# Separate closing step for layer 1 of the two-layer recurrence: the final candidate and gate sums, the final output and the last store

A Trainium2 kernel in raw Bass, reviewed for correctness before it was run.

## The reference

~~~python
import numpy as np
import jax
import jax.numpy as jnp
def _softmax(x, axis=-1):
    return jax.nn.softmax(x, axis=axis)
def _gelu(x):
    return jax.nn.gelu(x, approximate=True)
def _silu(x):
    return jax.nn.silu(x)
def _sigmoid(x):
    return jax.nn.sigmoid(x)
def _layernorm(x, axis=-1, eps=1e-05):
    m = jnp.mean(x, axis=axis, keepdims=True)
    v = jnp.var(x, axis=axis, keepdims=True)
    return (x - m) / jnp.sqrt(v + eps)
def _scatter_add(tgt, idx, src, axis=0):
    return tgt.at[idx].add(src)
def _segment_sum(src, seg, n):
    return jax.ops.segment_sum(src, seg, n)
kernel_name = 'mk_cond_resid_d2_seqx_r8_c2f0b0'
def setup_inputs(seed: int=0):
    np.random.seed(seed)
    _w = jnp.asarray
    def _rec_inputs():
        import jax
        import jax.numpy as jnp
        _rk = jax.random.key(seed)
        x = -0.000125 + 0.9999 * jax.random.normal(jax.random.fold_in(_rk, 1), (32, 128, 128), jnp.float32)
        _lenS = 128 - jax.random.randint(jax.random.fold_in(_rk, 7), (32,), 0, max(1, 128 // 4) + 1, jnp.int32)
        _lenS2 = 128 - jax.random.randint(jax.random.fold_in(_rk, 8), (32,), 0, max(1, 128 // 4) + 1, jnp.int32)
        cond_1024 = -0.00493535 + 1.00056 * jax.random.normal(jax.random.fold_in(_rk, 11), (32, 128), jnp.float32)
        return (x, cond_1024)
    x, cond_1024 = _rec_inputs()
    def _L0_cond_setup():
        import jax, jax.numpy as jnp
        import numpy as np
        import math
        N, T, D, H = (64, 64, 128, 128)
        key = jax.random.key(seed)
        k1, k2, k3, k4 = jax.random.split(key, 4)
        x = jax.random.normal(k1, (N, T, D), dtype=jnp.float32)
        h0 = jax.random.normal(k2, (N, H), dtype=jnp.float32)
        Wx = jax.random.normal(k3, (D, 4 * H), dtype=jnp.float32) / math.sqrt(D)
        Wh = jax.random.normal(k4, (H, 4 * H), dtype=jnp.float32) / math.sqrt(H)
        b = jnp.zeros((4 * H,), dtype=jnp.float32)
        return {'x': x, 'h0': h0, 'Wx': Wx, 'Wh': Wh, 'b': b}
    _L0_cond_all = _L0_cond_setup()
    _L0_cond_in = {k: v for k, v in _L0_cond_all.items() if k in ('Wx', 'Wh', 'b')}
    del _L0_cond_all
    def _L1_cond_setup():
        import jax, jax.numpy as jnp
        from jax import lax
        import numpy as np
        B, T, U = (64, 64, 128)
        key = jax.random.key(seed)
        k1, k2, k3 = jax.random.split(key, 3)
        x = jax.random.normal(k1, (B, T, U), dtype=jnp.float32)
        h0 = jax.random.normal(k2, (B, U), dtype=jnp.float32)
        limit = float(np.sqrt(6.0 / (2 * U + 2 * U)))
        weight = jax.random.uniform(k3, (2 * U, 2 * U), minval=-limit, maxval=limit, dtype=jnp.float32)
        bias = jnp.zeros((2 * U,), dtype=jnp.float32)
        return {'x': x, 'h0': h0, 'weight': weight, 'bias': bias}
    _L1_cond_all = _L1_cond_setup()
    _L1_cond_in = {k: v for k, v in _L1_cond_all.items() if k in ('weight', 'bias')}
    del _L1_cond_all
    return {'x': x, 'cond_1024': cond_1024, 'L0_cond_Wx': _L0_cond_in['Wx'], 'L0_cond_Wh': _L0_cond_in['Wh'], 'L0_cond_b': _L0_cond_in['b'], 'L1_cond_weight': _L1_cond_in['weight'], 'L1_cond_bias': _L1_cond_in['bias']}
def reference(x, cond_1024, L0_cond_Wx, L0_cond_Wh, L0_cond_b, L1_cond_weight, L1_cond_bias):
    import jax
    import jax.numpy as jnp
    def _L0_cond_ref(x, h0, Wx, Wh, b):
        import jax, jax.numpy as jnp
        import numpy as np
        import math
        N, T, D, H = (64, 64, 128, 128)
        Hdim = h0.shape[1]
        xW = jnp.einsum('ntd,dg->ntg', x, Wx) + b
        def step(carry, xw_t):
            prev_h, prev_c = carry
            a = xw_t + prev_h @ Wh
            i = jax.nn.sigmoid(a[:, :Hdim])
            f = jax.nn.sigmoid(a[:, Hdim:2 * Hdim])
            o = jax.nn.sigmoid(a[:, 2 * Hdim:3 * Hdim])
            g = jnp.tanh(a[:, 3 * Hdim:])
            next_c = f * prev_c + i * g
            next_h = o * jnp.tanh(next_c)
            return ((next_h, next_c), next_h)
        c0 = jnp.zeros_like(h0)
        _, hs = jax.lax.scan(step, (h0, c0), jnp.swapaxes(xW, 0, 1))
        return jnp.swapaxes(hs, 0, 1)
    def _L1_cond_ref(x, h0, weight, bias):
        import jax, jax.numpy as jnp
        from jax import lax
        import numpy as np
        B, T, U = (64, 64, 128)
        units = h0.shape[-1]
        def step(h, xt):
            cell_inputs = jnp.concatenate([xt, h], axis=-1)
            m = cell_inputs @ weight + bias
            g_act = m[:, :units]
            c_act = m[:, units:]
            c = jnp.tanh(c_act)
            g = jax.nn.sigmoid(g_act + 1.0)
            h_new = g * h + (1.0 - g) * c
            return (h_new, h_new)
        xs = jnp.swapaxes(x, 0, 1)
        _, ys = lax.scan(step, h0, xs)
        return jnp.swapaxes(ys, 0, 1)
    x = x + _L0_cond_ref(x, cond_1024, L0_cond_Wx, L0_cond_Wh, L0_cond_b)
    x = x + _L1_cond_ref(x, cond_1024, L1_cond_weight, L1_cond_bias)
    return x
_drawn_inputs = setup_inputs
def setup_inputs(seed=0):
    import zlib
    import numpy as np
    out = dict(_drawn_inputs(seed))
    spreads = {'L0_cond_b': (0.0, 0.1), 'L1_cond_bias': (0.0, 0.1)}
    factors = {}
    for name, (base, spread) in spreads.items():
        noise = np.random.default_rng([zlib.crc32(name.encode()), seed]).standard_normal(out[name].shape)
        drawn = base * np.exp(spread * noise) if base else spread * noise
        out[name] = jnp.asarray(drawn.astype(out[name].dtype))
    for name, factor in factors.items():
        out[name] = (out[name] * factor).astype(out[name].dtype)
    return out
~~~

## The kernel before

This version passed the check below.

~~~python
import concourse.bass as bass
from concourse import mybir
from contextlib import ExitStack
F32 = mybir.dt.float32
F16 = mybir.dt.float16
BF16 = mybir.dt.bfloat16
ALU = mybir.AluOpType
ACT = mybir.ActivationFunctionType
P = 128
N = 32
T = 128
GS = 8
HS = 4
HALVES = T // HS
BODY = 16
SLOTS = BODY // HS
CHUNKS = SLOTS + 2
RING = 8
PARTS = 4
QUADRANT = 32
ONE_ROW = 3 * QUADRANT
GATE_F, GATE_I, GATE_G, GATE_O = range(4)
NG = 4
BEGIN = (1, 3, 5, 7)
LIFT = 64.0
FP16_MAX = 65504.0
WARM = 15
def two_layer_recurrence(nc, xt, h_first, wx, wh, b, w1, out_t):
    xt_h = xt.rearrange("d (g c) -> g d c", g=HALVES)
    out_h = out_t.rearrange("d (g c) -> g d c", g=HALVES)
    ctx = ExitStack()
    with ctx:
        def sb(name, shape, dt=F32):
            return ctx.enter_context(nc.sbuf_tensor(name, shape, dt))
        def bank(name):
            return ctx.enter_context(nc.psum_tensor(name, [P, 512], F32))
        def sem(name):
            return ctx.enter_context(nc.semaphore(name))
        wx_s = sb("wx_s", [P, NG * P])
        wh_raw = sb("wh_raw", [P, NG * P])
        wh_rest = sb("wh_rest", [P, 3 * P])
        wh_third = sb("wh_third", [P, 3 * P], BF16)
        wh_scaled = sb("wh_scaled", [P, 3 * P])
        wh_fp16 = sb("wh_fp16", [P, 3 * P], F16)
        w1_raw = sb("w1_raw", [P, 2, 2 * P])
        w1x_gate = sb("w1x_gate", [P, P])
        w1x_scaled = sb("w1x_scaled", [P, 2 * P])
        w1x_rest = sb("w1x_rest", [P, 2 * P])
        w1x_third = sb("w1x_third", [P, 2 * P], BF16)
        w1x_fp16 = sb("w1x_fp16", [P, 2 * P], F16)
        w1h_scaled = sb("w1h_scaled", [P, 2 * P])
        w1h_rest = sb("w1h_rest", [P, 2 * P])
        w1h_third = sb("w1h_third", [P, 2 * P], BF16)
        bias_rows = sb("bias_rows", [NG + 2, P])
        bias_rest = sb("bias_rest", [NG + 2, P])
        bias_lhs = sb("bias_lhs", [P, P], BF16)
        pick_sum = sb("pick_sum", [P, NG + 2])
        pick = sb("pick", [P, NG + 2], BF16)
        ident = sb("ident", [P, P])
        blank = sb("blank", [P, SLOTS])
        xT = sb("xT", [P, CHUNKS * HS * N])
        condT = sb("condT", [P, N])
        cond_half = sb("cond_half", [P, N])
        hT = sb("hT", [P, RING, N])
        h_high = sb("h_high", [P, PARTS, N], F16)
        h_low = sb("h_low", [P, PARTS, N], F16)
        scan_add = sb("scan_add", [P, N, 2])
        cell_kept = sb("cell_kept", [P, N])
        out_gate = sb("out_gate", [P, N])
        acts1 = sb("acts1", [P, 3, RING, N])
        pair1 = sb("pair1", [P, 2, N])
        u_rest = sb("u_rest", [P, 2, N])
        u_low = sb("u_low", [P, 2, N], BF16)
        x1T = sb("x1T", [P, RING, N])
        outT = sb("outT", [P, SLOTS, HS * N])
        gate_banks = [bank(f"gate_{name}") for name in "figo"]
        cell_bank, act_bank = bank("cell_bank"), bank("act_bank")
        cell = cell_bank[:, 0:2 * N].rearrange("p (n two) -> p n two", two=2)
        tanh_c = act_bank[:, 0:N]
        spare = GS * N
        forget = gate_banks[GATE_F][:, spare:spare + N]
        scan_mul = act_bank[:, N:3 * N].rearrange("p (n two) -> p n two", two=2)
        a1 = [bank(f"a1_{i}") for i in range(2)]
        x_in = [sem(f"x_in{i}") for i in range(CHUNKS)]
        ahead_used = sem("ahead_used")
        cond_in, wx_in, wh_in, w1_in = sem("cond_in"), sem("wx_in"), sem("wh_in"), sem("w1_in")
        b_in = sem("b_in")
        out_free = [sem(f"out_free{i}") for i in range(SLOTS)]
        ident_zero, ident_ready = sem("ident_zero"), sem("ident_ready")
        pick_step, pick_ready, bias_ready = sem("pick_step"), sem("pick_ready"), sem("bias_ready")
        zeros_ready = sem("zeros_ready")
        wh_split, wh_scaled_ready, fp16_ready = sem("wh_split"), sem("wh_scaled_ready"), sem("fp16_ready")
        half_ready = sem("half_ready")
        w1_gate_ready, w1_scaled, w1_split = [sem(f"w1_{n}") for n in ("gate_ready", "scaled", "split")]
        f_summed, i_summed, g_summed, o_summed = [sem(f"{n}_summed") for n in "figo"]
        o_ready = sem("o_ready")
        f_ready, tanh_c_ready, cell_ready = sem("f_ready"), sem("tanh_c_ready"), sem("cell_ready")
        scan_in_ready = sem("scan_in_ready")
        high_ready, h_ready, low_ready = sem("high_ready"), sem("h_ready"), sem("low_ready")
        a1_summed, acts1_ready = sem("a1_summed"), sem("acts1_ready")
        pair1_ready = sem("pair1_ready")
        u_ready, u_rest_ready, u_low_ready = sem("u_ready"), sem("u_rest_ready"), sem("u_low_ready")
        x1_ready, out_ready = sem("x1_ready"), sem("out_ready")
        block = ctx.enter_context(nc.Block())
        def upper(ap):
            return ap.bitcast(BF16).rearrange("p (n two) -> p n two", two=2)[:, :, 1]
        def parts_of(scaled, rest, third, q):
            columns = slice(q * P, (q + 1) * P)
            return upper(scaled[:, columns]), upper(rest[:, columns]), third[:, columns]
        def u_of(j):
            return acts1[:, 1, j % RING, :]
        def gate_step(q, j):
            k = (j - BEGIN[q]) % GS
            return gate_banks[q][:, k * N:(k + 1) * N]
        def a1_step(j):
            o = (j % GS) * 2 * N
            return a1[j // GS % 2][:, o:o + 2 * N]
        def schedule(body):
            for s0 in range(0, T, BODY):
                body(s0, s0 == 0, s0 == T - BODY)
        @block.gpsimd
        def _(pool):
            nc.gpsimd.memset(ident[:, :], 0.0).then_inc(ident_zero, 1)
            pool.wait_ge(ident_zero, 1)
            nc.gpsimd.affine_select(out=ident[:, :], in_=ident[:, :], compare_op=ALU.not_equal, fill=1.0,
                                    base=0, pattern=[[-1, P]], channel_multiplier=1).then_inc(ident_ready, 1)
            pool.wait_ge(cond_in, 16)
            nc.gpsimd.tensor_scalar(cond_half[:, :], condT[:, :], 0.5, None, ALU.mult).then_inc(half_ready, 1)
            nc.gpsimd.tensor_scalar(u_of(RING - 1), condT[:, :], 2.0, None, ALU.mult).then_inc(u_ready, 1)
            pool.wait_ge(w1_scaled, 1)
            nc.gpsimd.tensor_tensor(w1x_rest[:, :], w1x_scaled[:, :], upper(w1x_scaled[:, :]),
                                    ALU.subtract).then_inc(w1_split, 1)
            pool.wait_ge(w1_split, 1)
            nc.gpsimd.tensor_tensor(w1x_third[:, :], w1x_rest[:, :], upper(w1x_rest[:, :]),
                                    ALU.subtract).then_inc(w1_split, 1)
            pool.wait_ge(w1_scaled, 2)
            nc.gpsimd.tensor_tensor(w1h_rest[:, :], w1h_scaled[:, :], upper(w1h_scaled[:, :]),
                                    ALU.subtract).then_inc(w1_split, 1)
            pool.wait_ge(w1_split, 3)
            nc.gpsimd.tensor_tensor(w1h_third[:, :], w1h_rest[:, :], upper(w1h_rest[:, :]),
                                    ALU.subtract).then_inc(w1_split, 1)
        @block.sync
        def _(sp):
            def load_x(h, chunk):
                sp.dma_start(xT[:, chunk * HS * N:(chunk + 1) * HS * N], xt_h[h]).then_inc(x_in[chunk], 16)
            def store(h, slot):
                sp.wait_ge(out_ready, h + 1)
                sp.dma_start(out_h[h], outT[:, slot, :]).then_inc(out_free[slot], 16)
            sp.dma_start(wx_s[:, :], wx).then_inc(wx_in, 16)
            load_x(0, 0)
            sp.dma_start(condT[:, :], h_first).then_inc(cond_in, 16)
            sp.wait_ge(wx_in, 16)
            load_x(2, 2)
            load_x(3, 3)
            for ahead in range(2):
                load_x(SLOTS + ahead, SLOTS + ahead)
            def body(b, load, load_ahead):
                for c in range(SLOTS):
                    h = SLOTS * b + c
                    if load_ahead and c == SLOTS - 1:
                        sp.wait_ge(ahead_used, b + 1)
                        for ahead in range(2):
                            load_x(SLOTS * (b + 2) + ahead, SLOTS + ahead)
                    if load:
                        sp.wait_ge(x1_ready, h + 1)
                        load_x(h + SLOTS, c)
                    store(h, c)
            body(0, True, True)
            with sp.Fori(1, T // BODY - 2) as b_reg:
                body(b_reg, True, True)
            body(T // BODY - 2, True, False)
            body(T // BODY - 1, False, False)
            for slot in range(SLOTS):
                sp.wait_ge(out_free[slot], 16 * (1 + HALVES // SLOTS))
        @block.tensor
        def _(pe):
            def project0(q, first, steps, begins=True):
                k = (first - BEGIN[q]) % GS
                return nc.tensor.matmul(gate_banks[q][:, k * N:(k + steps) * N], wx_s[:, q * P:(q + 1) * P],
                                        xT[:, first * N:(first + steps) * N], start=begins, stop=False,
                                        skip_group_check=True)
            def bias0(q, first, steps=GS, begins=False):
                k = (first - BEGIN[q]) % GS
                nc.tensor.matmul(gate_banks[q][:, k * N:(k + steps) * N], bias_lhs[:, :],
                                 pick[:, q:q + 1].to_broadcast([P, steps * N]),
                                 start=begins, stop=False, skip_group_check=True)
            def half1(c, half):
                return a1[c][:, half * GS * N:(half + 1) * GS * N].rearrange("p (t g n) -> p t g n", t=HS, g=2)
            def project1(q, c, half, first):
                weights = w1x_gate[:, :] if q == 0 else w1_raw[:, 0, P:2 * P]
                return nc.tensor.matmul(half1(c, half)[:, :, q, :], weights,
                                        xT[:, first * N:(first + HS) * N].rearrange("p (t n) -> p t n", t=HS),
                                        start=q == 0 and half == 0, stop=False, skip_group_check=True)
            def bias1(c, half):
                nc.tensor.matmul(half1(c, half), bias_lhs[:, :],
                                 pick[:, NG:NG + 2].unsqueeze(1).unsqueeze(3).to_broadcast([P, HS, 2, N]),
                                 start=False, stop=False, skip_group_check=True)
            def first_state(q, done):
                nc.tensor.matmul(gate_step(q, 0), wh_raw[:, q * P:(q + 1) * P], condT[:, :],
                                 start=False, stop=True, skip_group_check=True).then_inc(done, 1)
            def forget_sum(j):
                nc.tensor.matmul(gate_step(GATE_F, j), wh_raw[:, GATE_F * P:(GATE_F + 1) * P],
                                 hT[:, (j - 1) % RING, :], start=False, stop=True,
                                 skip_group_check=True).then_inc(f_summed, 1)
            def high(q, j):
                for weights in parts_of(wh_scaled, wh_rest, wh_third, q - 1):
                    nc.tensor.matmul(gate_step(q, j), weights, h_high[:, (j - 1) % PARTS, :],
                                     start=False, stop=False, skip_group_check=True)
            def low(q, j, done):
                nc.tensor.matmul(gate_step(q, j), wh_fp16[:, (q - 1) * P:q * P], h_low[:, (j - 1) % PARTS, :],
                                 start=False, stop=True, skip_group_check=True).then_inc(done, 1)
            def layer1_input(j):
                for q in range(2):
                    to = a1_step(j)[:, q * N:(q + 1) * N]
                    for weights in parts_of(w1x_scaled, w1x_rest, w1x_third, q):
                        nc.tensor.matmul(to, weights, h_high[:, j % PARTS, :],
                                         start=False, stop=False, skip_group_check=True)
                    nc.tensor.matmul(to, w1x_fp16[:, q * P:(q + 1) * P], h_low[:, j % PARTS, :],
                                     start=False, stop=False, skip_group_check=True)
            def layer1_state(j, parts, moving):
                for q in range(2):
                    for weights in parts_of(w1h_scaled, w1h_rest, w1h_third, q)[:parts]:
                        mm = nc.tensor.matmul(a1_step(j)[:, q * N:(q + 1) * N], weights, moving, start=False, stop=parts == 1, skip_group_check=True)
                return mm
            def layer1_high(r, j):
                pe.wait_ge(u_ready, r + 1)
                layer1_state(j, 3, upper(u_of(j - 1)))
            def layer1_first():
                pe.wait_ge(half_ready, 1)
                for q, state in ((0, cond_half), (1, condT)):
                    mm = nc.tensor.matmul(a1_step(0)[:, q * N:(q + 1) * N], w1_raw[:, 1, q * P:(q + 1) * P],
                                          state[:, :], start=False, stop=True, skip_group_check=True)
                mm.then_inc(a1_summed, 1)
            def layer1_rest(r, j):
                pe.wait_ge(u_rest_ready, r)
                layer1_state(j, 2, upper(u_rest[:, (j - 1) % 2, :]))
            def layer1_low(r, j):
                pe.wait_ge(u_low_ready, r)
                layer1_state(j, 1, u_low[:, (j - 1) % 2, :]).then_inc(a1_summed, 1)
            ones = nc.const_aps.tensor(1.0, [P, 1], BF16)
            def warm(c, times):
                for _ in range(times):
                    nc.tensor.matmul(a1[c][:, 0:2 * P], ones.to_broadcast([P, P]),
                                     ones.to_broadcast([P, 2 * P]), start=True, stop=True,
                                     skip_group_check=True)
            warm(1, WARM)
            pe.wait_ge(x_in[0], 16)
            pe.wait_ge(wx_in, 16)
            pe.wait_ge(pick_ready, 1)
            pe.wait_ge(bias_ready, 1)
            project0(GATE_I, 0, 3)
            bias0(GATE_I, 0, 3)
            pe.wait_ge(x_in[1], 16)
            project0(GATE_G, 0, 5)
            bias0(GATE_G, 0, 5)
            pe.wait_ge(wh_in, 16)
            pe.wait_ge(cond_in, 16)
            first_state(GATE_G, g_summed)
            first_state(GATE_I, i_summed)
            project0(GATE_O, 0, 7)
            bias0(GATE_O, 0, 7)
            first_state(GATE_O, o_summed)
            def body(s0, first, last):
                for j in range(BODY):
                    s, m, k = s0 + j, j // GS, j % GS
                    r, l = s - 1, (j - 1) % BODY
                    if not (first and j == 0):
                        pe.wait_ge(h_ready, s)
                        forget_sum(j)
                        if first and j == 1:
                            pe.wait_ge(wh_split, 2)
                        pe.wait_ge(high_ready, s)
                        high(GATE_G, j)
                        if first and j == 1:
                            pe.wait_ge(fp16_ready, 1)
                        pe.wait_ge(low_ready, s)
                        low(GATE_G, j, g_summed)
                        high(GATE_I, j)
                        low(GATE_I, j, i_summed)
                        high(GATE_O, j)
                        low(GATE_O, j, o_summed)
                        if first and j == 1:
                            pe.wait_ge(w1_gate_ready, 1)
                            project1(0, 0, 0, 0)
                            project1(1, 0, 0, 0)
                            bias1(0, 0)
                            pe.wait_ge(w1_scaled, 1)
                            pe.wait_ge(w1_split, 2)
                            pe.wait_ge(fp16_ready, 2)
                            layer1_input(l)
                            layer1_first()
                        else:
                            pe.wait_ge(acts1_ready, s - 1)
                            if first and j == 2:
                                project1(0, 0, 1, HS)
                                bias1(0, 1)
                                pe.wait_ge(w1_split, 4)
                            if first and j == 3:
                                project1(1, 0, 1, HS)
                            layer1_input(l)
                            layer1_high(r, l)
                    ends = last and m == 1
                    next1 = (m + 1) * GS
                    a, b = j + 1, j + HS
                    a_steps, b_steps = (max(min(HS, BODY - t), 0) if ends else HS for t in (a, b))
                    if k == 0:
                        if m == 0:
                            pe.wait_ge(x_in[0], s0 + 16)
                            pe.wait_ge(x_in[1], s0 + 16)
                        if not (first and j == 0):
                            pe.wait_ge(scan_in_ready, 2 * s + 1)
                        project0(GATE_F, a, a_steps)
                    if k == 1:
                        if not ends:
                            pe.wait_ge(x_in[2 if m == 0 else 4], s0 + 16)
                        pe.wait_ge(scan_in_ready, 2 * s + 1)
                        project0(GATE_F, b, b_steps, False)
                    if k == 2:
                        pe.wait_ge(scan_in_ready, 2 * s + 1)
                        project0(GATE_I, a, a_steps)
                    if k == 3:
                        if not ends:
                            pe.wait_ge(x_in[3 if m == 0 else 5], s0 + 16)
                        pe.wait_ge(scan_in_ready, 2 * s + 1)
                        project0(GATE_I, b, b_steps, False)
                    if k == 4:
                        pe.wait_ge(scan_in_ready, 2 * s + 1)
                        project0(GATE_G, a, a_steps)
                    if k == 5 and not ends:
                        pe.wait_ge(scan_in_ready, 2 * s + 1)
                        project0(GATE_G, b, b_steps, False)
                    layer1_runs = not (first and j < 2)
                    bias_steps = BODY - a if ends else GS
                    if k == 6:
                        if first and m == 0:
                            bias1(1, 0)
                        if not ends:
                            bias1(1 - m, 1)
                    if k == 7 and not ends:
                        project1(1, 1 - m, 1, next1 + HS)
                    if layer1_runs:
                        layer1_rest(r, l)
                    if k == 6:
                        pe.wait_ge(o_ready, s + 1)
                        bias0(GATE_O, a, bias_steps, True)
                    if layer1_runs:
                        layer1_low(r, l)
                    if k == 6:
                        project0(GATE_O, a, a_steps, False)
                    if k == 7 and not ends:
                        pe.wait_ge(o_ready, s + 1)
                        mm = project0(GATE_O, b, b_steps, False)
                        if m == 1:
                            mm.then_inc(ahead_used, 1)
                    if k in (0, 2, 4):
                        bias0((GATE_F, GATE_I, GATE_G)[k // 2], a, bias_steps)
                    if first and m == 0:
                        if k in (3, 4):
                            project1(0, 1, k - 3, next1 + (k - 3) * HS)
                    elif k == 2 and not ends:
                        bias1(1 - m, 0)
                    if k in (1, 3, 5) and not ends and not (first and j < 4):
                        project1(k // 4, 1 - m, k // 2 % 2, next1 + k // 2 % 2 * HS)
                    if ends and k not in (0, 2, 4):
                        warm(0, 4 if k in (5, 7) else 2)
            schedule(body)
            pe.wait_ge(acts1_ready, T - 1)
            pe.wait_ge(low_ready, T)
            layer1_input(BODY - 1)
            layer1_high(T - 1, BODY - 1)
            layer1_rest(T - 1, BODY - 1)
            layer1_low(T - 1, BODY - 1)
        @block.scalar
        def _(act):
            act.dma_start(bias_rows[:, :], b).then_inc(b_in, 16)
            act.dma_start(wh_raw[:, :], wh).then_inc(wh_in, 16)
            act.dma_start(xT[:, HS * N:2 * HS * N], xt_h[1]).then_inc(x_in[1], 16)
            act.dma_start(w1_raw[:, :, :], w1.rearrange("(h k) n -> k h n", h=2)).then_inc(w1_in, 16)
            act.wait_ge(zeros_ready, 1)
            nc.scalar.activation(blank[:, 0:1], blank[:, 0:1], ACT.Sigmoid)
            act.wait_ge(wh_in, 16)
            nc.scalar.activation(wh_scaled[:, :], wh_raw[:, P:4 * P], ACT.Copy,
                                 scale=1.0 / LIFT).then_inc(wh_scaled_ready, 1)
            def scale_input(q):
                return nc.scalar.activation(w1x_scaled[:, q * P:(q + 1) * P], w1_raw[:, 0, q * P:(q + 1) * P],
                                            ACT.Copy, scale=0.5 * (q + 1) / LIFT)
            def scale_state(q):
                return nc.scalar.activation(w1h_scaled[:, q * P:(q + 1) * P], w1_raw[:, 1, q * P:(q + 1) * P],
                                            ACT.Copy, scale=0.25 * (q + 1))
            def gate(out, q, j, func):
                return nc.scalar.activation(out, gate_step(q, j), func)
            def gates(s, j, first):
                if not first:
                    act.wait_ge(f_summed, s)
                    gate(forget, GATE_F, j, ACT.Sigmoid).then_inc(f_ready, 1)
                act.wait_ge(g_summed, s + 1)
                gate(scan_add[:, :, 0], GATE_G, j, ACT.Tanh)
                act.wait_ge(i_summed, s + 1)
                gate(scan_mul[:, :, 1], GATE_I, j, ACT.Sigmoid).then_inc(scan_in_ready, 1)
                if first:
                    act.wait_ge(w1_in, 16)
                    scale_input(0)
                    scale_input(1).then_inc(w1_scaled, 1)
                act.wait_ge(o_summed, s + 1)
                gate(out_gate[:, :], GATE_O, j, ACT.Sigmoid).then_inc(o_ready, 1)
            def state(s):
                act.wait_ge(cell_ready, s + 1)
                nc.scalar.activation(tanh_c[:, :], cell[:, :, 1], ACT.Tanh).then_inc(tanh_c_ready, 1)
                nc.scalar.activation(cell_kept[:, :], cell[:, :, 1], ACT.Copy)
            def layer1(r, j):
                i = (j - 1) % RING
                act.wait_ge(a1_summed, r + 1)
                nc.scalar.activation(acts1[:, 0:3:2, i, :], a1_step(j).rearrange("p (g n) -> p g n", g=2),
                                     ACT.Tanh).then_inc(acts1_ready, 1)
            def body(s0, first, last):
                for j in range(BODY):
                    s = s0 + j
                    gates(s, j, first and j == 0)
                    if first and j == 1:
                        scale_state(1).then_inc(w1_scaled, 1)
                    state(s)
                    if first and j == 0:
                        nc.scalar.activation(w1x_gate[:, :], w1_raw[:, 0, 0:P], ACT.Copy,
                                             scale=0.5).then_inc(w1_gate_ready, 1)
                        scale_state(0)
                    if not (first and j == 0):
                        layer1(s - 1, (j - 1) % BODY)
            schedule(body)
            layer1(T - 1, BODY - 1)
        @block.vector
        def _(dve):
            steps = [0]
            def then(ins):
                steps[0] += 1
                ins.then_inc(pick_step, 1)
                dve.wait_ge(pick_step, steps[0])
            for slot in range(SLOTS):
                nc.vector.memset(blank[:, slot:slot + 1], 0.0).then_inc(out_free[slot], 16)
            nc.vector.memset(scan_mul.rearrange("p n two -> p (n two)"), 0.0)
            nc.vector.memset(scan_add[:, :, :].rearrange("p n two -> p (n two)"), 0.0).then_inc(zeros_ready, 1)
            then(nc.vector.memset(bias_lhs[:, :], 0.0))
            nc.vector.memset(bias_lhs[ONE_ROW:P, :], 1.0)
            dve.wait_ge(ident_ready, 1)
            then(nc.vector.tensor_tensor(pick_sum[:, :], ident[:, 0:NG + 2], ident[:, QUADRANT:QUADRANT + NG + 2],
                                         ALU.add))
            then(nc.vector.tensor_tensor(pick_sum[:, :], pick_sum[:, :],
                                         ident[:, 2 * QUADRANT:2 * QUADRANT + NG + 2], ALU.add))
            then(nc.vector.tensor_tensor(pick_sum[:, NG:NG + 1], pick_sum[:, NG:NG + 1],
                                         ident[:, ONE_ROW:ONE_ROW + 1], ALU.add))
            nc.vector.tensor_copy(pick[:, 0:NG], pick_sum[:, 0:NG])
            nc.vector.tensor_scalar(pick[:, NG:NG + 1], pick_sum[:, NG:NG + 1], 0.5, None, ALU.mult)
            nc.vector.tensor_copy(pick[:, NG + 1:NG + 2], pick_sum[:, NG + 1:NG + 2]).then_inc(pick_ready, 1)
            dve.wait_ge(b_in, 16)
            then(nc.vector.tensor_tensor(bias_rest[:, :], bias_rows[:, :], upper(bias_rows[:, :]), ALU.subtract))
            nc.vector.tensor_tensor(bias_lhs[0:NG + 2, :], bias_rest[:, :], upper(bias_rest[:, :]), ALU.subtract)
            nc.vector.tensor_copy(bias_lhs[QUADRANT:QUADRANT + NG + 2, :], upper(bias_rest[:, :]))
            nc.vector.tensor_copy(bias_lhs[2 * QUADRANT:2 * QUADRANT + NG + 2, :],
                                  upper(bias_rows[:, :])).then_inc(bias_ready, 1)
            dve.wait_ge(wh_scaled_ready, 1)
            nc.vector.tensor_tensor(wh_rest[:, :], wh_scaled[:, :], upper(wh_scaled[:, :]),
                                    ALU.subtract).then_inc(wh_split, 1)
            dve.wait_ge(wh_split, 1)
            nc.vector.tensor_tensor(wh_third[:, :], wh_rest[:, :], upper(wh_rest[:, :]),
                                    ALU.subtract).then_inc(wh_split, 1)
            def to_fp16(out, scaled):
                nc.vector.tensor_scalar(out, scaled, FP16_MAX, -FP16_MAX, ALU.min, ALU.max).then_inc(fp16_ready, 1)
            def keep(s):
                dve.wait_ge(f_ready, s)
                nc.vector.tensor_tensor(scan_add[:, :, 1], forget, cell_kept[:, :],
                                        ALU.mult).then_inc(scan_in_ready, 1)
            def scan(s):
                dve.wait_ge(scan_in_ready, 2 * s + 1)
                nc.vector.tensor_tensor_scan(cell[:, :, :].rearrange("p n two -> p (n two)"),
                                             scan_mul.rearrange("p n two -> p (n two)"),
                                             scan_add[:, :, :].rearrange("p n two -> p (n two)"),
                                             0.0, ALU.mult, ALU.add).then_inc(cell_ready, 1)
            def hidden(s, j):
                dve.wait_ge(tanh_c_ready, s + 1)
                nc.vector.tensor_tensor(hT[:, j % RING, :], out_gate[:, :], tanh_c[:, :], ALU.mult).then_inc(h_ready, 1)
                nc.vector.scalar_tensor_tensor(out=h_high[:, j % PARTS, :], in0=out_gate[:, :], scalar=LIFT,
                                               in1=tanh_c[:, :], op0=ALU.mult, op1=ALU.mult).then_inc(high_ready, 1)
            def hidden_low(s, j):
                dve.wait_ge(high_ready, s + 1)
                nc.vector.scalar_tensor_tensor(out=h_low[:, j % PARTS, :], in0=hT[:, j % RING, :], scalar=LIFT,
                                               in1=h_high[:, j % PARTS, :], op0=ALU.mult,
                                               op1=ALU.subtract).then_inc(low_ready, 1)
            def layer1_pair(r, j):
                i = (j - 1) % RING
                dve.wait_ge(acts1_ready, r + 1)
                nc.vector.scalar_tensor_tensor(out=pair1[:, 0, :], in0=acts1[:, 0, i, :], scalar=1.0,
                                               in1=acts1[:, 1, i, :], op0=ALU.add, op1=ALU.mult)
                nc.vector.scalar_tensor_tensor(out=pair1[:, 1, :], in0=acts1[:, 0, i, :], scalar=1.0,
                                               in1=acts1[:, 2, i, :], op0=ALU.subtract,
                                               op1=ALU.mult).then_inc(pair1_ready, 1)
            def layer1_state(r, j):
                dve.wait_ge(pair1_ready, r + 1)
                nc.vector.scalar_tensor_tensor(out=u_of(j), in0=pair1[:, 0, :], scalar=0.5,
                                               in1=pair1[:, 1, :], op0=ALU.mult,
                                               op1=ALU.subtract).then_inc(u_ready, 1)
            def layer1_rest(r, j):
                dve.wait_ge(u_ready, r + 2)
                nc.vector.tensor_tensor(u_rest[:, j % 2, :], u_of(j), upper(u_of(j)),
                                        ALU.subtract).then_inc(u_rest_ready, 1)
            def layer1_low(r, j):
                dve.wait_ge(u_rest_ready, r + 1)
                nc.vector.tensor_tensor(u_low[:, j % 2, :], u_rest[:, j % 2, :], upper(u_rest[:, j % 2, :]),
                                        ALU.subtract).then_inc(u_low_ready, 1)
            def add_layer0(s, j, x_count):
                i, slot = j % RING, j // HS
                dve.wait_ge(h_ready, s + HS)
                dve.wait_ge(x_in[slot], x_count)
                nc.vector.tensor_tensor(x1T[:, i:i + HS, :].rearrange("p t n -> p (t n)"),
                                        hT[:, i:i + HS, :].rearrange("p t n -> p (t n)"),
                                        xT[:, j * N:(j + HS) * N], ALU.add).then_inc(x1_ready, 1)
            def add_layer1(j, steps, free):
                i, slot, o = j % RING, j // HS, j % HS * N
                if o == 0:
                    dve.wait_ge(out_free[slot], free)
                done = nc.vector.scalar_tensor_tensor(
                    out=outT[:, slot, o:o + steps * N],
                    in0=acts1[:, 1, i:i + steps, :].rearrange("p t n -> p (t n)"), scalar=0.5,
                    in1=x1T[:, i:i + steps, :].rearrange("p t n -> p (t n)"), op0=ALU.mult, op1=ALU.add)
                if (j + steps) % HS == 0:
                    done.then_inc(out_ready, 1)
            def body(s0, first):
                for j in range(BODY):
                    s = s0 + j
                    l0, l1 = [(j - back) % BODY for back in (1, 2)]
                    layer1_runs = not (first and j < 2)
                    if not (first and j == 0):
                        hidden(s - 1, l0)
                        hidden_low(s - 1, l0)
                    if layer1_runs:
                        layer1_pair(s - 2, l1)
                        layer1_state(s - 2, l1)
                    if not (first and j == 0):
                        keep(s)
                    if layer1_runs:
                        layer1_rest(s - 2, l1)
                    scan(s)
                    if layer1_runs:
                        layer1_low(s - 2, l1)
                    if first and j == 0:
                        to_fp16(wh_fp16[:, :], wh_scaled[:, :])
                    if first and j == 1:
                        dve.wait_ge(w1_scaled, 1)
                        to_fp16(w1x_fp16[:, :], w1x_scaled[:, :])
                    if j % HS == 0 and s:
                        add_layer0(s - HS, (j - HS) % BODY, s0 + 16 if j else s0)
                    if j % HS == 2 and s > HS:
                        add_layer1((j - HS - 2) % BODY, HS, s0 + 16 if j > HS else s0)
            for s0 in range(0, T, BODY):
                body(s0, s0 == 0)
            hidden(T - 1, BODY - 1)
            hidden_low(T - 1, BODY - 1)
            layer1_pair(T - 2, BODY - 2)
            add_layer0(T - HS, BODY - HS, T)
            layer1_state(T - 2, BODY - 2)
            layer1_rest(T - 2, BODY - 2)
            layer1_low(T - 2, BODY - 2)
            add_layer1(BODY - HS, HS - 1, T)
            layer1_pair(T - 1, BODY - 1)
            layer1_state(T - 1, BODY - 1)
            dve.wait_ge(u_ready, T + 1)
            add_layer1(BODY - 1, 1, T)
_INS = ["x", "cond_1024", "L0_cond_Wx", "L0_cond_Wh", "biases", "L1_cond_weight"]
def kernel(**inputs):
    import numpy as _np
    import concourse.bacc as _bacc
    from concourse import mybir as _mybir
    from concourse.bass_utils import run_bass_kernel_spmd as _run
    nc = _bacc.Bacc("TRN2", target_bir_lowering=False, num_devices=1)
    x = _np.asarray(inputs["x"])
    n, t, d = x.shape
    def _by_gate(w):
        w = _np.asarray(w)
        return _np.concatenate([w[:, q * d:(q + 1) * d] for q in (1, 0, 3, 2)], axis=1)
    laid = {
        "x": x.transpose(2, 1, 0).reshape(d, t * n),
        "cond_1024": _np.asarray(inputs["cond_1024"]).T,
        "L0_cond_Wx": _by_gate(inputs["L0_cond_Wx"]),
        "L0_cond_Wh": _by_gate(inputs["L0_cond_Wh"]),
        "biases": _np.concatenate([_by_gate(_np.asarray(inputs["L0_cond_b"]).reshape(1, -1)).reshape(NG, d),
                                   _np.asarray(inputs["L1_cond_bias"]).reshape(2, d)]),
        "L1_cond_weight": _np.asarray(inputs["L1_cond_weight"]),
    }
    arrays, args = {}, []
    for name in _INS:
        a = _np.ascontiguousarray(laid[name])
        arrays[f"in_{name}_dram"] = a
        args.append(nc.dram_tensor(f"in_{name}_dram", a.shape, _mybir.dt.from_np(a.dtype), kind="ExternalInput").ap())
    out = nc.dram_tensor("out_0_dram", (d, t * n), F32, kind="ExternalOutput").ap()
    two_layer_recurrence(nc, *args, out)
    r = _run(nc, [arrays], core_ids=[0])
    return _np.ascontiguousarray(r.results[0]["out_0_dram"].reshape(d, t, n).transpose(2, 1, 0))
~~~

## The change

The change shortens the tail after the last recurrence step. The last layer-1 candidate gets its own accumulation in a free gate bank, with input and bias added early. Its tanh can then run while the gate sum is still finishing, and the state product is one fp32 matmul per half instead of a three-way split. The Vector engine computes the last output directly as x1 + u/4 + c/2 + z/2·(u/2 − c), with the terms that need neither c nor z done first. The final store is split, so the first three steps leave while the last is still being computed.

~~~diff
--- before.py
+++ after.py
@@ -72,16 +72,18 @@
         u_rest = sb("u_rest", [P, 2, N])
         u_low = sb("u_low", [P, 2, N], BF16)
         x1T = sb("x1T", [P, RING, N])
         outT = sb("outT", [P, SLOTS, HS * N])
+        last = sb("last", [P, 4, N])
         gate_banks = [bank(f"gate_{name}") for name in "figo"]
         cell_bank, act_bank = bank("cell_bank"), bank("act_bank")
         cell = cell_bank[:, 0:2 * N].rearrange("p (n two) -> p n two", two=2)
         tanh_c = act_bank[:, 0:N]
         spare = GS * N
         forget = gate_banks[GATE_F][:, spare:spare + N]
         scan_mul = act_bank[:, N:3 * N].rearrange("p (n two) -> p n two", two=2)
         a1 = [bank(f"a1_{i}") for i in range(2)]
+        last_candidate = gate_banks[GATE_G][:, 0:N]
         x_in = [sem(f"x_in{i}") for i in range(CHUNKS)]
         ahead_used = sem("ahead_used")
         cond_in, wx_in, wh_in, w1_in = sem("cond_in"), sem("wx_in"), sem("wh_in"), sem("w1_in")
         b_in = sem("b_in")
@@ -100,8 +102,9 @@
         a1_summed, acts1_ready = sem("a1_summed"), sem("acts1_ready")
         pair1_ready = sem("pair1_ready")
         u_ready, u_rest_ready, u_low_ready = sem("u_ready"), sem("u_rest_ready"), sem("u_low_ready")
         x1_ready, out_ready = sem("x1_ready"), sem("out_ready")
+        last_step, last_half = sem("last_step"), sem("last_half")
         block = ctx.enter_context(nc.Block())
         def upper(ap):
             return ap.bitcast(BF16).rearrange("p (n two) -> p n two", two=2)[:, :, 1]
         def parts_of(scaled, rest, third, q):
@@ -153,9 +156,9 @@
             load_x(2, 2)
             load_x(3, 3)
             for ahead in range(2):
                 load_x(SLOTS + ahead, SLOTS + ahead)
-            def body(b, load, load_ahead):
+            def body(b, load, load_ahead, last=False):
                 for c in range(SLOTS):
                     h = SLOTS * b + c
                     if load_ahead and c == SLOTS - 1:
                         sp.wait_ge(ahead_used, b + 1)
@@ -163,16 +166,24 @@
                             load_x(SLOTS * (b + 2) + ahead, SLOTS + ahead)
                     if load:
                         sp.wait_ge(x1_ready, h + 1)
                         load_x(h + SLOTS, c)
-                    store(h, c)
+                    if last and c == SLOTS - 1:
+                        o = (HS - 1) * N
+                        sp.wait_ge(out_ready, HALVES)
+                        sp.dma_start(out_h[h][:, 0:o], outT[:, c, 0:o]).then_inc(last_half, 16)
+                        sp.wait_ge(out_ready, HALVES + 1)
+                        sp.dma_start(out_h[h][:, o:], outT[:, c, o:]).then_inc(out_free[c], 16)
+                    else:
+                        store(h, c)
             body(0, True, True)
             with sp.Fori(1, T // BODY - 2) as b_reg:
                 body(b_reg, True, True)
             body(T // BODY - 2, True, False)
-            body(T // BODY - 1, False, False)
+            body(T // BODY - 1, False, False, True)
             for slot in range(SLOTS):
                 sp.wait_ge(out_free[slot], 16 * (1 + HALVES // SLOTS))
+            sp.wait_ge(last_half, 16)
         @block.tensor
         def _(pe):
             def project0(q, first, steps, begins=True):
                 k = (first - BEGIN[q]) % GS
@@ -236,8 +247,27 @@
                 layer1_state(j, 2, upper(u_rest[:, (j - 1) % 2, :]))
             def layer1_low(r, j):
                 pe.wait_ge(u_low_ready, r)
                 layer1_state(j, 1, u_low[:, (j - 1) % 2, :]).then_inc(a1_summed, 1)
+            def layer1_last(j):
+                pe.wait_ge(scan_in_ready, 2 * T - 1)
+                nc.tensor.matmul(last_candidate, w1_raw[:, 0, P:2 * P], xT[:, j * N:(j + 1) * N],
+                                 start=True, stop=False, skip_group_check=True)
+                nc.tensor.matmul(last_candidate, bias_lhs[:, :], pick[:, NG + 1:NG + 2].to_broadcast([P, N]),
+                                 start=False, stop=False, skip_group_check=True)
+                pe.wait_ge(acts1_ready, T - 1)
+                pe.wait_ge(low_ready, T)
+                sums = ((1, last_candidate), (0, a1_step(j)[:, 0:N]))
+                for q, to in sums:
+                    for weights in parts_of(w1x_scaled, w1x_rest, w1x_third, q):
+                        nc.tensor.matmul(to, weights, h_high[:, j % PARTS, :],
+                                         start=False, stop=False, skip_group_check=True)
+                    nc.tensor.matmul(to, w1x_fp16[:, q * P:(q + 1) * P], h_low[:, j % PARTS, :],
+                                     start=False, stop=False, skip_group_check=True)
+                pe.wait_ge(u_ready, T)
+                for q, to in sums:
+                    nc.tensor.matmul(to, w1h_scaled[:, q * P:(q + 1) * P], u_of(j - 1),
+                                     start=False, stop=True, skip_group_check=True).then_inc(a1_summed, 1)
             ones = nc.const_aps.tensor(1.0, [P, 1], BF16)
             def warm(c, times):
                 for _ in range(times):
                     nc.tensor.matmul(a1[c][:, 0:2 * P], ones.to_broadcast([P, P]),
@@ -361,16 +391,11 @@
                         bias1(1 - m, 0)
                     if k in (1, 3, 5) and not ends and not (first and j < 4):
                         project1(k // 4, 1 - m, k // 2 % 2, next1 + k // 2 % 2 * HS)
                     if ends and k not in (0, 2, 4):
-                        warm(0, 4 if k in (5, 7) else 2)
+                        warm(0, {5: 3, 6: 1, 7: 4}.get(k, 2))
             schedule(body)
-            pe.wait_ge(acts1_ready, T - 1)
-            pe.wait_ge(low_ready, T)
-            layer1_input(BODY - 1)
-            layer1_high(T - 1, BODY - 1)
-            layer1_rest(T - 1, BODY - 1)
-            layer1_low(T - 1, BODY - 1)
+            layer1_last(BODY - 1)
         @block.scalar
         def _(act):
             act.dma_start(bias_rows[:, :], b).then_inc(b_in, 16)
             act.dma_start(wh_raw[:, :], wh).then_inc(wh_in, 16)
@@ -424,10 +449,16 @@
                                              scale=0.5).then_inc(w1_gate_ready, 1)
                         scale_state(0)
                     if not (first and j == 0):
                         layer1(s - 1, (j - 1) % BODY)
+            def layer1_last(j):
+                i = (j - 1) % RING
+                act.wait_ge(a1_summed, T)
+                nc.scalar.activation(acts1[:, 2, i, :], last_candidate, ACT.Tanh).then_inc(acts1_ready, 1)
+                act.wait_ge(a1_summed, T + 1)
+                nc.scalar.activation(acts1[:, 0, i, :], a1_step(j)[:, 0:N], ACT.Tanh).then_inc(acts1_ready, 1)
             schedule(body)
-            layer1(T - 1, BODY - 1)
+            layer1_last(BODY - 1)
         @block.vector
         def _(dve):
             steps = [0]
             def then(ins):
@@ -519,10 +550,32 @@
                 done = nc.vector.scalar_tensor_tensor(
                     out=outT[:, slot, o:o + steps * N],
                     in0=acts1[:, 1, i:i + steps, :].rearrange("p t n -> p (t n)"), scalar=0.5,
                     in1=x1T[:, i:i + steps, :].rearrange("p t n -> p (t n)"), op0=ALU.mult, op1=ALU.add)
-                if (j + steps) % HS == 0:
+                if steps == HS:
                     done.then_inc(out_ready, 1)
+                return done
+            def last_result(j):
+                i = (j - 1) % RING
+                z, u, c = [acts1[:, a, i, :] for a in range(3)]
+                x1_u, x1_u_c, toward, step = [last[:, a, :] for a in range(4)]
+                dve.wait_ge(x1_ready, HALVES)
+                nc.vector.scalar_tensor_tensor(out=x1_u, in0=u, scalar=0.25, in1=x1T[:, j % RING, :],
+                                               op0=ALU.mult, op1=ALU.add).then_inc(last_step, 1)
+                add_layer1(BODY - HS, HS - 1, T).then_inc(out_ready, 1)
+                dve.wait_ge(acts1_ready, T)
+                dve.wait_ge(last_step, 1)
+                nc.vector.scalar_tensor_tensor(out=toward, in0=u, scalar=0.5, in1=c,
+                                               op0=ALU.mult, op1=ALU.subtract).then_inc(last_step, 1)
+                nc.vector.scalar_tensor_tensor(out=x1_u_c, in0=c, scalar=0.5, in1=x1_u,
+                                               op0=ALU.mult, op1=ALU.add).then_inc(last_step, 1)
+                dve.wait_ge(acts1_ready, T + 1)
+                dve.wait_ge(last_step, 2)
+                nc.vector.scalar_tensor_tensor(out=step, in0=z, scalar=0.5, in1=toward,
+                                               op0=ALU.mult, op1=ALU.mult).then_inc(last_step, 1)
+                dve.wait_ge(last_step, 4)
+                nc.vector.tensor_tensor(outT[:, SLOTS - 1, (HS - 1) * N:], x1_u_c, step,
+                                        ALU.add).then_inc(out_ready, 1)
             def body(s0, first):
                 for j in range(BODY):
                     s = s0 + j
                     l0, l1 = [(j - back) % BODY for back in (1, 2)]
@@ -553,17 +606,11 @@
                 body(s0, s0 == 0)
             hidden(T - 1, BODY - 1)
             hidden_low(T - 1, BODY - 1)
             layer1_pair(T - 2, BODY - 2)
+            layer1_state(T - 2, BODY - 2)
             add_layer0(T - HS, BODY - HS, T)
-            layer1_state(T - 2, BODY - 2)
-            layer1_rest(T - 2, BODY - 2)
-            layer1_low(T - 2, BODY - 2)
-            add_layer1(BODY - HS, HS - 1, T)
-            layer1_pair(T - 1, BODY - 1)
-            layer1_state(T - 1, BODY - 1)
-            dve.wait_ge(u_ready, T + 1)
-            add_layer1(BODY - 1, 1, T)
+            last_result(BODY - 1)
 _INS = ["x", "cond_1024", "L0_cond_Wx", "L0_cond_Wh", "biases", "L1_cond_weight"]
 def kernel(**inputs):
     import numpy as _np
     import concourse.bacc as _bacc
~~~

## The check

The check is the build for the chip, then a run in the instruction-level simulator with its race detector on. The run must end, and the outputs must be finite and agree with the reference within bounds. The ways it can end:

A. it passes
B. a data race: two accesses to the same memory (SBUF, PSUM or DRAM) that nothing orders, a PSUM bank conflict among them
C. a semaphore race: a wait that different increments can meet, or an increment or clear that is not ordered with a wait and can change what the wait sees
D. deadlock or hang: instructions wait on each other for ever, whether the build finds the cycle, the simulator stops, or the run times out
E. NaN or inf turns up in an output or on the way
F. wrong values: finite, but they differ from the reference by more than the check allows
G. a read of memory that was never written or still holds another tile's data, or an access out of bounds
H. the build refuses the kernel: no space, an operand or instruction that the hardware rules do not allow, or a check of the builder such as low-precision accumulation
I. the chip stops the program with an error

## The review, before the run

**Bank reuse, the riskiest part.** `last_candidate = gate_banks[GATE_G][:, 0:N]` is opened with `start=True`, which clears the written bits of the whole G bank.
- Step 15 of the body sits in the same bank at k=(15−5)%8=2, columns 64:96. Its sum must be finished and read before the clear.
- The sum is issued earlier on the in-order PE queue. The guard on the read is `pe.wait_ge(scan_in_ready, 2 * T - 1)`.
- That semaphore gets 1 at step 0 and 2 at each later step, so 255 in total. The wait therefore needs every increment, including ACT's sigmoid of I, which follows the G tanh on ACT's queue.
- Column 0 last held step 13, which was read long before. No other G projection remains.
- ACT reads `last_candidate` at `a1_summed` T while PE writes only `a1[1]`, a different bank.

**The gate sum in `a1[1]`.** Columns 448:480 already hold input and bias from the m=0 half of the last body, where `ends` is false. `pe.wait_ge(acts1_ready, T - 1)` comes before the new writes, so ACT has finished reading `a1_step(14)` in that bank. The candidate half of step 15 stays partly summed and is never read. The changed `warm` calls touch only `a1[0]`, so their new counts change timing only.

**Counts.**
- `a1_summed`: T−1 from the loop, then two increments. ACT waits for T and T+1.
- `acts1_ready`: T−1 from the loop, then two. DVE waits for T, then T+1.
- `u_ready`: one from Pool plus T−1 from DVE gives T, which is what PE waits for. Nothing waits for T+1 any more.
- `u_rest_ready` and `u_low_ready`: the loop makes T−2, and PE's largest wait in the loop is r=T−2. Dropping the last pair strands nobody.
- `x1_ready`: 31 in the loop plus one is 32 = HALVES.
- `out_ready`: 31 full groups (s=6 to 126), then the three-step part makes 32 and the final add 33. SP waits for HALVES and HALVES+1. Changing the test to `steps == HS` leaves the loop's increments as they were.
- `out_free[3]`: 16 plus seven stores is 128 = T before slot 3 is rewritten. It ends at 144, and `last_half` is waited for separately.

**Same-engine reads on DVE.**
- `u` is written by `layer1_state(T - 2, ...)`, now placed before `add_layer0`. The wait on `x1_ready` HALVES therefore covers both `u` and `x1T`, by the in-order completion that `hidden_low` already relies on for `hT`.
- `x1_u` is read after `last_step` 1, `toward` after 2, and `x1_u_c` and `step` after 4. Only DVE increments that semaphore.

**Indices.** `u_of(14)`, z and c all use ring slot 6, and x1 for step 15 uses slot 7. ACT writes acts1 rows 0 and 2 while PE may still read row 1, so the bytes are disjoint. `xT[:, 15*N:16*N]` lies in chunk 3, whose load PE awaited at m=0, k=3 with count 128.

**Stores.** `outT[:, c, 0:o]` and `outT[:, c, o:]` are disjoint in SBUF, and so are their columns in DRAM. The final DVE write cannot touch what the first DMA reads.

**Numerics.** With g=(1+z)/2 and u=2h, the new state is u/4 + c/2 + (z/2)(u/2 − c), as coded. `w1h_scaled` is 0.25(q+1)·W, so its product with u gives W·h/2 for the gate and W·h for the candidate. The fp32 product replaces the split form and loses no precision. The bias columns match `bias1`.

**Names, space and waits.** The tensor `last` is hidden only inside functions that have their own `last` parameter, and the DVE code sees the tensor. All eight banks were already allocated and only a view is added; 512 bytes per partition and two semaphores fit. DVE produces `low_ready` T and `u_ready` T before it waits on ACT for `acts1_ready` T and T+1, so there is no cycle.

The place that deserves the least trust is the reopened G bank. Its single wait is exact.

A 93%, B 3%, C 1%, D 1%, E 0.3%, F 1%, G 0.3%, H 0.3%, I 0.1%.

Forecast: A

## The result

The version passed the check. It also gave the right result on a Trainium2 chip.

## An earlier try

An earlier version of this change failed with a data race:

~~~text
PsumBankConflict: PSUM bank conflict (core 0): Activation READ(a1_1) and the earlier PE WRITE(a1_1) both use PSUM bank 7, partitions 0-31, and nothing orders them: the earlier instruction is PE instruction #4513 and engine Activation is only synchronized with PE instructions through #4512. Two engines may not access one 2048-byte PSUM bank within the same 32-partition quadrant at the same time, reads included and whether or not their bytes overlap (here partitions 0-127 on PE and 0-127 on Activation): the bank is one single-ported RAM per partition and the hardware does not arbitrate. On trn2 the NEFF runs to completion and NRT reports TRAINIUM_NC_ERROR_TYPE_PSUM_COLLISION (NRT_EXEC_COMPLETED_WITH_ERR, code 1004), a colliding read can return corrupted data and a colliding Activation or DVE write is mostly dropped; measured for every pairing of a PE write, an Activation read or write and a DVE read or write in one block, clean across quadrants and across banks. Order the two with a semaphore wait, or put them on different banks. (neuron-cc's scheduler fences such pairs, in a pass concourse does not run; Tile serializes the accesses to each PSUM bank.)
[cut]
~~~

From that version to this one:

~~~diff
--- before.py
+++ after.py
@@ -82,6 +82,7 @@
         forget = gate_banks[GATE_F][:, spare:spare + N]
         scan_mul = act_bank[:, N:3 * N].rearrange("p (n two) -> p n two", two=2)
         a1 = [bank(f"a1_{i}") for i in range(2)]
+        last_candidate = gate_banks[GATE_G][:, 0:N]
         x_in = [sem(f"x_in{i}") for i in range(CHUNKS)]
         ahead_used = sem("ahead_used")
         cond_in, wx_in, wh_in, w1_in = sem("cond_in"), sem("wx_in"), sem("wh_in"), sem("w1_in")
@@ -248,10 +249,24 @@
                 pe.wait_ge(u_low_ready, r)
                 layer1_state(j, 1, u_low[:, (j - 1) % 2, :]).then_inc(a1_summed, 1)
             def layer1_last(j):
+                pe.wait_ge(scan_in_ready, 2 * T - 1)
+                nc.tensor.matmul(last_candidate, w1_raw[:, 0, P:2 * P], xT[:, j * N:(j + 1) * N],
+                                 start=True, stop=False, skip_group_check=True)
+                nc.tensor.matmul(last_candidate, bias_lhs[:, :], pick[:, NG + 1:NG + 2].to_broadcast([P, N]),
+                                 start=False, stop=False, skip_group_check=True)
+                pe.wait_ge(acts1_ready, T - 1)
+                pe.wait_ge(low_ready, T)
+                sums = ((1, last_candidate), (0, a1_step(j)[:, 0:N]))
+                for q, to in sums:
+                    for weights in parts_of(w1x_scaled, w1x_rest, w1x_third, q):
+                        nc.tensor.matmul(to, weights, h_high[:, j % PARTS, :],
+                                         start=False, stop=False, skip_group_check=True)
+                    nc.tensor.matmul(to, w1x_fp16[:, q * P:(q + 1) * P], h_low[:, j % PARTS, :],
+                                     start=False, stop=False, skip_group_check=True)
                 pe.wait_ge(u_ready, T)
-                for q in (1, 0):
-                    nc.tensor.matmul(a1_step(j)[:, q * N:(q + 1) * N], w1h_scaled[:, q * P:(q + 1) * P],
-                                     u_of(j - 1), start=False, stop=True, skip_group_check=True).then_inc(a1_summed, 1)
+                for q, to in sums:
+                    nc.tensor.matmul(to, w1h_scaled[:, q * P:(q + 1) * P], u_of(j - 1),
+                                     start=False, stop=True, skip_group_check=True).then_inc(a1_summed, 1)
             ones = nc.const_aps.tensor(1.0, [P, 1], BF16)
             def warm(c, times):
                 for _ in range(times):
@@ -379,9 +394,6 @@
                     if ends and k not in (0, 2, 4):
                         warm(0, {5: 3, 6: 1, 7: 4}.get(k, 2))
             schedule(body)
-            pe.wait_ge(acts1_ready, T - 1)
-            pe.wait_ge(low_ready, T)
-            layer1_input(BODY - 1)
             layer1_last(BODY - 1)
         @block.scalar
         def _(act):
@@ -441,7 +453,7 @@
             def layer1_last(j):
                 i = (j - 1) % RING
                 act.wait_ge(a1_summed, T)
-                nc.scalar.activation(acts1[:, 2, i, :], a1_step(j)[:, N:2 * N], ACT.Tanh).then_inc(acts1_ready, 1)
+                nc.scalar.activation(acts1[:, 2, i, :], last_candidate, ACT.Tanh).then_inc(acts1_ready, 1)
                 act.wait_ge(a1_summed, T + 1)
                 nc.scalar.activation(acts1[:, 0, i, :], a1_step(j)[:, 0:N], ACT.Tanh).then_inc(acts1_ready, 1)
             schedule(body)
~~~

## Which parts matter

Each of these was run through the same check:

- the change without its part at lines 523 to 565 (from `if (j + steps) % HS == 0:`) of the kernel before: failed with a data race ("RaceCondition: Single-core race (core 0) / READ(acts1) without proper synchronization with prior op WRITE(acts1) which is Activation instruction #907, but this READ is only synchronized with Activation instructions through #906. / Prior Instruction I-7489 : ACT Activation wait:S[a1_summed]>=129 out=[dt.float32@acts1_set+192:[[768, 128], [1, 32]]] in=[dt.float32@a1_1_set+448:[[512, 128], [1, 32]], 0, 1, 0] func=ActivationFunctionType.Tanh  update:S[acts1_ready]++1")

## Why

**Candidate sum and gate sum overlap by design.** In `layer1_last` on PE, `sums` puts q=1 first. The candidate's product raises `a1_summed` to T=128, and the gate's product raises it to T+1. ACT starts on `act.wait_ge(a1_summed, T)`, so its tanh can run while PE is still writing the gate product.

That is legal only because the two sums lie in different PSUM banks. `last_candidate = gate_banks[GATE_G][:, 0:N]` is in the G bank. `a1_step(15)` starts at column 7·64=448 of `a1[1]`.

The earlier try decides this. It issued the two state products in the same order with the same two counts, but ACT read `a1_step(j)[:, N:2 * N]`, columns 480:512 of `a1_1`. PE's next write was the gate half in that bank. The tool reported a PSUM bank conflict, although the bytes are disjoint. Moving the candidate to another bank removed it. The Trainium skill's "PSUM — Partial Sum Buffer" states the same rule: engines must be kept apart by bank and quadrant, not by address.

**Reopening the G bank.** The first candidate matmul has `start=True` and lands on columns 0:32. Step 13 used those columns before, since (13−5)%8=0. Steps 14 and 15 are beside it in the same bank.

Two things must be over: PE's sums, which come earlier in its own queue, and ACT's read of step 15's gate. `pe.wait_ge(scan_in_ready, 2 * T - 1)` covers the read. Step 0 adds one and steps 1 to 127 add two each, 255 in all, so 2T−1 needs every increment. ACT's increment sits on the sigmoid of I, which follows the G tanh in its queue.

A wait for 254 could be met with ACT's last increment still missing, which would leave that tanh unordered (not run). No later `project0(GATE_G, ...)` needs the bank.

**Two increments for the last activation.** `acts1_ready` gets 127 from the loop, then one for c and one for z. DVE's `toward` and `x1_u_c` need only u, c and `x1_u`, so T is enough for c. `step` reads z and waits for T+1.

The run with the Vector part left out shows what this guards. The old `layer1_pair(T - 1, ...)` waits for `acts1_ready` T and reads z. The detector named the ACT write at offset 192, row 0 of ring slot 6, which itself waits for `a1_summed` 129. That run put back the whole old Vector tail, so it does not test each new wait alone.

**DVE's own chain.** `x1_u` is guarded by `last_step` 1, `toward` by 2, and `x1_u_c` and `step` by 4. u is written before `add_layer0`, so `dve.wait_ge(x1_ready, HALVES)` on the in-order Vector queue covers both u and `x1T`.

**Stores.** The loop gives `out_ready` 31 increments, the three-step part makes 32 and the final add 33. SP waits for `HALVES` and `HALVES + 1`, and the two stores touch disjoint columns. The test `steps == HS` keeps the loop's counts. If the three-step call kept the old test, (12+3)%4 would not be zero either; the explicit `.then_inc(out_ready, 1)` on its return value supplies the count.

**Numerics.** With z the tanh of the half gate and u=2h, u/4 + c/2 + (z/2)(u/2 − c) equals g·h + (1−g)·c. Scales 0.25 and 0.5 in `w1h_scaled` match u=2h.

**Not settled.** No run drops a single wait, restores the split state product in the tail, or varies the `warm` counts. No timing is shown, so nothing says how much the tail gained.

## On a chip

For this version a chip run is reported, and it gave the right result on a Trainium2, so the simulator pass is borne out on that point. One correct run does not by itself prove the ordering. That rests on the semaphore waits in the code and on the race detector, because the Trainium skill's "PSUM — Partial Sum Buffer" says colliding accesses are not arbitrated and depend on the two streams meeting.

## The review in hindsight

The forecast was right. The deciding step is "ACT reads `last_candidate` at `a1_summed` T while PE writes only `a1[1]`, a different bank." This is exactly what the earlier try lacked. The count line "DVE waits for T, then T+1" is the other one a run confirms: with the old Vector tail the read of z raced with ACT's second tanh.

The review named the reopened G bank as the place deserving least trust and checked its wait with a full count of 255. The place that had actually failed before was the PE and ACT overlap, which got one line. The line was correct.

One statement goes further than its support: the fp32 product "loses no precision". Neither the code nor a run measures that; the check shows only that the result stays within the bounds.

## What to carry to other kernels

When a change makes one engine read part of a PSUM result while TensorE still writes the rest, check the banks of the two, not their columns. If they share a bank and quadrant, either move one to another bank and check what else uses that bank, or wait for the last write and hold later writes to the bank until the read is done. When one activation is split in two with a semaphore increment each, go through every consumer of that semaphore: a wait that used to mean both halves are ready now means only the first.
